# A change to a kernel

A Trainium2 kernel in raw Bass. Each change is traced through the code before it is run; then its result is given, and at the end why.

## The inputs

From the reference program:

~~~python
kernel_name = 'mk_gnn_preln_d1_gnn_r32_f8d3ec'
~~~

The reference program's inputs, by name, type and shape:

~~~text
x: float32 [50000, 128]
src: int32 [25000]
dst: int32 [25000]
L0_gnn_W1_0: float32 [256, 128]
L0_gnn_b1_0: float32 [128]
L0_gnn_W2_0: float32 [128, 128]
L0_gnn_b2_0: float32 [128]
L0_gnn_ln_g0: float32 [128]
L0_gnn_ln_b0: float32 [128]
L0_gnn_W1_1: float32 [256, 128]
L0_gnn_b1_1: float32 [128]
L0_gnn_W2_1: float32 [128, 128]
L0_gnn_b2_1: float32 [128]
L0_gnn_ln_g1: float32 [128]
L0_gnn_ln_b1: float32 [128]
~~~

## The kernel

This version passes the check below. Parts that the changes do not touch are left out, as marked.

~~~python
from contextlib import ExitStack
import concourse.bass as bass
from concourse import mybir
F32 = mybir.dt.float32
BF16 = mybir.dt.bfloat16
I32 = mybir.dt.int32
ALU = mybir.AluOpType
ACT = mybir.ActivationFunctionType
AX = mybir.AxisListType
P = 128
EPS = 1e-5
SLOPE = 0.01
HALO = 8
WIDE = P + 2 * HALO
K = 4
RX = 4
RM = 3
RB = 3
RW = 6
RO = 3
RC = 3
RH = 4
RP = 3
W = 112
PARTS = 3
def build(nc, x, src, dst, weights, out):
    N, D = x.shape
    E = src.shape[0]
    NODE_TILES = -(-N // P)
    ROW = 2 * P
    PAIRS = -(-E // ROW)
    EDGE_TILES = 2 * PAIRS
    NPAD = -(-N // (4 * P)) * 4 * P
    SUM_TILES = NPAD // P + 1
    GROUPS = EDGE_TILES // K
    assert EDGE_TILES % K == 0
    COLS = K * P
    SLOTS = GROUPS * COLS
    SPAN = HALO + ROW + HALO
    NODE_GROUPS = NPAD // COLS
    assert NODE_GROUPS == 2 * GROUPS
    LINE = 16
    LINES = NODE_TILES // LINE + 1
    STARTS = LINES * LINE
    PB, CB = P.bit_length() - 1, LINE.bit_length() - 1
    AHEAD = 448
    LAST = N - P
    h_dram = [nc.dram_tensor(f"h{l}_rows", [NPAD, D], F32, kind="Internal").ap() for l in range(2)]
    sums_dram = nc.dram_tensor("sums_rows", [SUM_TILES * P, D], F32, kind="Internal").ap()
    dst_dram = nc.dram_tensor("dst_lines", [EDGE_TILES, WIDE], F32, kind="Internal").ap()
    count_dram = nc.dram_tensor("counts", [EDGE_TILES, PARTS, P], BF16, kind="Internal").ap()
    b_dram = nc.dram_tensor("b_rows", [SLOTS + P, D + 1], F32, kind="Internal").ap()
    part_dram = nc.dram_tensor("dst_parts", [2, EDGE_TILES, WIDE], BF16, kind="Internal").ap()
    starts_dram = nc.dram_tensor("starts", [STARTS], I32, kind="Internal").ap()
    with ExitStack() as ctx:
        def sb(name, shape, dt=F32):
            return ctx.enter_context(nc.sbuf_tensor(name, shape, dt))
        def sem(name):
            return ctx.enter_context(nc.semaphore(name))
        def per_layer(name):
            return [sem(f"{name}{l}") for l in range(2)]
        e_h1T = sb("e_h1T", [P, GROUPS, COLS])
        h1_flat = e_h1T[:, :, :].rearrange("p g c -> p (g c)")
        def over(g, shape):
            size = 1
            for n in shape[1:]:
                size *= n
            view = h1_flat[0:shape[0], g * COLS:g * COLS + size]
            names = "abc"[0:len(shape) - 1]
            sizes = {name: n for name, n in zip(names, shape[1:])}
            return view.rearrange(f"p ({' '.join(names)}) -> p {' '.join(names)}", **sizes)
        ident = sb("ident", [P, P])
# ... lines 73 to 97 left out
        LINE_OUT = 16 * (3 + PARTS)
# ... lines 99 to 136 left out
        psum = [ctx.enter_context(nc.psum_tensor(f"psum{i}", [P, K, P], F32)) for i in range(8)]
# ... lines 138 to 152 left out
        MASKS = 9
        CONSTS = 11
        COLS_MADE = 2
# ... lines 156 to 189 left out
        NODE_V = [5, 7, 8]
        EDGE_V, EDGE_T = 13, 6
# ... lines 192 to 197 left out
        RT = 4
# ... lines 199 to 204 left out
        e_yT = sb("e_yT", [P, COLS])
        e_zs = sb("e_zs", [P, COLS])
        e_v = sb("e_v", [P, 2, COLS])
        e_yn = sb("e_yn", [P, K, D])
        e_rows = sb("e_rows", [P, RP, K, D + 1])
        w_win = sb("w_win", [P, RW, K, D + 1])
        w_rel = sb("w_rel", [P, RW, K])
        w_oh = sb("w_oh", [P, RH, K, P])
        w_out = sb("w_out", [P, RO, K, D])
        x_ring = [e_x[:, c, 0, :, :] for c in range(RX)] + [w_out[:, c, :, :] for c in range(RO)] + [e_zs[:, :].rearrange("p (k d) -> p k d", k=K)]
        RQ = RX + RO + 1
        n_stats = sb("n_stats", [P, 12, 6])
# ... lines 217 to 226 left out
        n_shift = sb("n_shift", [P, 12])
# ... lines 228 to 230 left out
        rows_out = [sem(f"rows_out_{k}") for k in range(RP)]
        win_in = [sem(f"win_in_{k}") for k in range(RW)]
# ... lines 233 to 239 left out
        z_summed, z_sloped, z_made, hid_made = per_layer("z_summed"), sem("z_sloped"), sem("z_made"), per_layer("hid_made")
        m_summed, m_made, same_made = sem("m_summed"), sem("m_made"), per_layer("same_made")
        y_summed, yT_copied = per_layer("y_summed"), per_layer("yT_copied")
        y_turned, y_normed = sem("y_turned"), sem("y_normed")
# ... lines 244 to 247 left out
        nodes_sloped, nodes_raised = sem("nodes_sloped"), sem("nodes_raised")
        rel_made, oh_made = per_layer("rel_made"), per_layer("oh_made")
        placed, nodes_made = per_layer("placed"), sem("nodes_made")
        hi_turned, hi_copied = sem("hi_turned"), sem("hi_copied")
        b_h, b_z, b_m, b_e, b_f, b_p = psum[0], psum[1], psum[2], psum[5], psum[6], psum[7]
        b_y = (psum[3], psum[4])
        def flat(bank):
            return bank[:, :, :].rearrange("p a b -> p (a b)")
        b_line = [flat(b)[:, 0:2 * WIDE] for b in (psum[1], psum[2])]
        def wait_apart(eng, semaphore, value):
            eng.wait_ge(semaphore, value)
            eng.sem_inc(waited, 1)
        def sp_general(sp):
            def node_step(k, base, n):
                table = x if k == 0 else sums_dram
                sp.dma_start(g_rows[:, 0, :], table[bass.ds(base, P), :]).then_inc(node_in[k], 16)
                if k == 2:
                    sp.dma_start(g_x[:, :], x[bass.ds(base, P), :]).then_inc(node_in[k], 16)
                wait_apart(sp, node_vector[k], NODE_V[k] * n + NODE_V[k])
                target = (h_dram[0], h_dram[1], out)[k]
                sp.dma_start(target[bass.ds(base, P), :], g_node[:, 4, :]).then_inc(node_out[k], 16)
                wait_apart(sp, node_out[k], 16 * n + 16)
            sp.wait_ge(weights_made, 1)
# ... lines 271 to 280 left out
        def pool_general(pool):
# ... lines 282 to 285 left out
            for l in range(2):
                pool.wait_ge(node_out[l], 16 * NODE_TILES)
                pool.wait_ge(sums_zeroed, 16 * (l + 1))
                with pool.Fori(0, EDGE_TILES) as t:
                    wait_apart(pool, edge_vector[l], EDGE_V * t + 7)
                    for c, table in enumerate((h_dram[l][0:N, :], h_dram[l][0:N, :], sums_dram)):
                        pool.indirect_dma_start(g_rows[:, c, :], None, table,
                                                bass.IndirectOffsetOnAxis(g_idx[:, c:c + 1], 0)).then_inc(edge_in[l], 16)
                    wait_apart(pool, edge_vector[l], EDGE_V * t + EDGE_V)
                    pool.indirect_dma_start(sums_dram, bass.IndirectOffsetOnAxis(g_idx[:, 2:3], 0),
                                            g_msg[:, 1, :], None).then_inc(edge_out[l], 16)
                    wait_apart(pool, edge_out[l], 16 * t + 16)
        def scalar_general(act):
            act.wait_ge(weights_made, 1)
            for k in range(3):
                with act.Fori(0, NODE_TILES) as n:
                    act.wait_ge(node_vector[k], NODE_V[k] * n + 2)
                    nc.scalar.activation(g_root[:, 0:1], g_mean[:, 1:2], ACT.Sqrt,
                                         bias=eps_col[:, 0:1]).then_inc(node_root[k], 1)
        def vector_general(dve):
            dve.wait_ge(blanks_made, 4)
            def node_steps(k, n, steps):
                def step(ins):
                    steps[0] += 1
                    ins.then_inc(node_vector[k], 1)
                    wait_apart(dve, node_vector[k], NODE_V[k] * n + steps[0])
# ... lines 312 to 331 left out
                def step(ins):
                    count[0] += 1
                    ins.then_inc(edge_vector[l], 1)
                    wait_apart(dve, edge_vector[l], EDGE_V * t + count[0])
# ... lines 336 to 367 left out
        def tensor_general(pe):
            for l in range(2):
                with pe.Fori(0, EDGE_TILES) as t:
                    def after(dve_steps):
                        pe.wait_ge(edge_vector[l], EDGE_V * t + dve_steps)
                    after(1)
                    nc.tensor.transpose(psum[0][:, 0, :], g_key[:, :], ident[:, :]).then_inc(edge_tensor[l], 1)
                    pe.wait_ge(edge_in[l], 48 * t + 48)
                    for c in range(2):
# ... lines 377 to 380 left out
                    nc.tensor.matmul(psum[2][:, 0, :], g_hT[:, 1, :], w1[l][:, 1, :], start=False,
                                     stop=True).then_inc(edge_tensor[l], 1)
                    after(10)
                    nc.tensor.transpose(psum[3][:, 0, :], g_hid[:, 1, :], ident[:, :]).then_inc(edge_tensor[l], 1)
                    after(11)
                    nc.tensor.matmul(psum[4][:, 0, :], g_hidT[:, :], w2[l][:, :], start=True,
                                     stop=True).then_inc(edge_tensor[l], 1)
                    after(12)
                    nc.tensor.matmul(psum[5][:, 0, :], g_same[:, 0, :], g_msg[:, 0, :], start=True,
                                     stop=True).then_inc(edge_tensor[l], 1)
        R0, R1 = 6, 4
        LINE_AHEAD = 0
        STEPS = (GROUPS + R0 + 4, GROUPS + R1 + 5)
        def active(g):
            return 0 <= g < GROUPS
        def uses(g, ring):
            return g // ring + 1
        def in_layer(l, g, ring, total):
            return uses(g, ring) + (len(range(g % ring, total, ring)) if l == 1 else 0)
        def need(eng, semaphore, count):
            if count > 0:
                eng.wait_ge(semaphore, count)
        def load_nodes(eng, to, w, signal):
            first = w * COLS
            if first + COLS <= N:
                eng.dma_start(to[:, :, :], x[first:first + COLS, :].rearrange("(j p) d -> p j d", p=P)).then_inc(signal, 16)
            else:
                whole = (N - first) // P
                for j in range(whole):
                    eng.dma_start(to[:, j, :], x[first + j * P:first + (j + 1) * P, :]).then_inc(signal, 16)
                eng.dma_start(to[0:N % P, whole, :], x[N - N % P:N, :]).then_inc(signal, 16)
        def loads_of(w):
            first = w * COLS
            return 16 if first + COLS <= N else 16 * ((N - first) // P + 1)
        def store_nodes(eng, l, w):
            first = w * COLS
            signal, rows = (stored[0][w % RO], w_out[:, w % RO, :, :]) if l == 0 else (stored[1][w % RQ], x_ring[w % RQ])
            if l == 0 or first + COLS <= N:
                eng.dma_start((h_dram[1], out)[l][first:first + COLS, :].rearrange("(j p) d -> p j d", p=P), rows).then_inc(signal, 16)
            else:
                whole = (N - first) // P
                eng.dma_start(out[first:first + whole * P, :].rearrange("(j p) d -> p j d", p=P), rows[:, 0:whole, :]).then_inc(signal, 16)
                eng.dma_start(out[N - N % P:N, :], rows[0:N % P, whole, :]).then_inc(signal, 16)
        def all_stored(l, slot):
            ring = (RO, RQ)[l]
            return 16 * len(range(slot, NODE_GROUPS, ring)) + (16 if l == 1 and slot == (NODE_GROUPS - 1) % ring else 0)
        def line_parts(b):
            return e_line[0:2, b % RB, :, :].rearrange("p k c -> p (k c)").bitcast(BF16)[:, 0:K * WIDE]
        def windows(u):
            return range(2 * u, 2 * u + 2) if active(u) else ()
        def store_rows(eng, l, r):
            eng.wait_ge(rows_made[l], r + 1)
            eng.dma_start(b_dram[r * COLS:(r + 1) * COLS, :].rearrange("(k p) d -> p k d", p=P),
                          e_rows[:, r % RP, :, :]).then_inc(rows_out[r % RP], 16)
        def sp_fast(sp):
            starts = [sp.alloc_register(f"start_{j}") for j in range(K)]
            def load_line(l, b):
                need(sp, same_made[0] if l == 0 else line_spread, b - RB + 1)
                if l == 1 and b < RB:
                    sp.wait_ge(same_made[0], GROUPS)
                if l == 0:
                    sp.dma_start(e_line[:, b % RB, :, :].rearrange("p k c -> p (k c)"),
                                 dst_dram[b * K:(b + 1) * K, :].rearrange("k c -> (k c)").partition_broadcast(P)).then_inc(line_in[b % RB], 16)
                else:
                    sp.dma_start(line_parts(b), part_dram[:, b * K:(b + 1) * K, :].rearrange("h k c -> h (k c)")).then_inc(line_in[b % RB], 16)
            def load_count(l, q):
                if q >= RC:
                    if l == 0:
                        sp.wait_ge(y_summed[0], max(q - RC, 1))
                    else:
                        sp.wait_ge(m_finished, q - RC + 1)
                elif l == 1:
                    sp.wait_ge(y_summed[0], GROUPS)
                tiles = count_dram[q * K:(q + 1) * K, :, :]
                if l == 0:
                    sp.dma_start(e_count[0:PARTS, q % RC, :].rearrange("c (k i) -> c k i", k=K), tiles.rearrange("k c i -> c k i")).then_inc(count_in[q % RC], 16)
                else:
                    sp.dma_start(e_count[:, q % RC, 0:P], tiles.rearrange("k c i -> (k c) i")).then_inc(count_in[q % RC], 16)
            def load_windows(l, u):
                last = min(u + 1, GROUPS - 1)
                for q in range(max(last - RP + 1, 0), last + 1):
                    sp.wait_ge(rows_out[q % RP], 16 * in_layer(l, q, RP, GROUPS))
                for w in windows(u):
                    need(sp, placed[l], w - RW + 1)
                    if l == 1 and w < RW:
                        sp.wait_ge(placed[0], NODE_GROUPS)
                    sp.load(starts, start_row[0:1, w * K:(w + 1) * K])
                    for j in range(K):
                        at = sp.snap(starts[j], min_val=0, max_val=E)
                        sp.dma_start(w_win[0:W, w % RW, j, :], b_dram[bass.ds(at, W), :]).then_inc(win_in[w % RW], 16)
            sp.wait_ge(parts_cast, 1)
            for h in range(2):
                halves = part_dram[h, :, :].rearrange("(p a) c -> p a c", a=2)
                for a in range(2):
                    sp.dma_start(halves[:, a, :], part_rows[h][:, a * P:a * P + WIDE]).then_inc(parts_out, 16)
            for s in range(-2, STEPS[0] + 1):
                if s == 4:
                    sp.wait_ge(consts_made, 1)
                    for k in range(K):
                        sp.dma_start(b2_block[k * PARTS:(k + 1) * PARTS, k, :], bias_rows[:, 1, :]).then_inc(block_out, 16)
                    sp.dma_start(w_win[W:W + 1, :, :, 0:D].rearrange("p w k d -> p (w k) d"), const_rows[0:1, 0, :].unsqueeze(1).to_broadcast([1, RW * K, D])).then_inc(const_out, 16)
                if active(s + LINE_AHEAD):
                    load_line(0, s + LINE_AHEAD)
                if active(s - 1):
                    load_count(0, s - 1)
                for w in windows(s - R0 - 5):
                    sp.wait_ge(nodes_made, w + 1)
                    store_nodes(sp, 0, w)
                if active(s - R0 - 2):
                    load_windows(0, s - R0 - 2)
                if active(s - R0):
                    store_rows(sp, 0, s - R0)
            for s in range(-2, STEPS[1] + 1):
                if active(s + 2):
                    load_line(1, s + 2)
                if active(s - 2):
                    load_count(1, s - 2)
                if s == -2:
                    sp.wait_ge(parts_out, 64)
                    sp.wait_ge(placed[0], NODE_GROUPS)
                    sp.dma_start(w_win[W:W + 1, :, :, 0:D].rearrange("p w k d -> p (w k) d"), const_rows[0:1, 1, :].unsqueeze(1).to_broadcast([1, RW * K, D])).then_inc(const_out, 16)
                if active(s - R1 - 2):
                    load_windows(1, s - R1 - 2)
            for slot in range(RQ):
                sp.wait_ge(stored[1][slot], all_stored(1, slot))
        def gather_first(pool, g):
            for k in range(K):
                c = g * K + k
                pool.indirect_dma_start(e_x[:, g, 0, k, :], None, x, bass.IndirectOffsetOnAxis(first_dst[:, c:c + 1], 0)).then_inc(xi_in[g], 16)
            if g == 0:
                pool.wait_ge(first_src_in, 16)
            for k in range(K):
                c = g * K + k
                pool.indirect_dma_start(e_x[:, g, 1, k, :], None, x, bass.IndirectOffsetOnAxis(first_src[:, c:c + 1], 0)).then_inc(xj_in[g], 16)
        def gather(pool, l, g):
            table = x if l == 0 else h_dram[1][0:N, :]
            slot = g % RX
            if l == 0:
                need(pool, normed, g - RX + 1)
                need(pool, i_normed, g - RX + 1)
                for k in range(K):
                    pool.indirect_dma_start(e_x[:, slot, 0, k, :], None, table,
                                            bass.IndirectOffsetOnAxis(dst_idx[:, g * K + k:g * K + k + 1], 0)).then_inc(xi_in[slot], 16)
            else:
                need(pool, z_made, g - RX + 1)
                if g < RX:
                    pool.wait_ge(normed, GROUPS)
            for k in range(K):
                pool.indirect_dma_start(e_x[:, slot, 1, k, :], None, table,
                                        bass.IndirectOffsetOnAxis(src_cols[:, g * K + k:g * K + k + 1], 0)).then_inc(xj_in[slot], 16)
        def pool_fast(pool):
            for g in range(RX, GROUPS):
                gather(pool, 0, g)
            for slot in range(RO):
                pool.wait_ge(stored[0][slot], all_stored(0, slot))
            for s in range(-2, STEPS[1] + 1):
                if active(s + 2):
                    gather(pool, 1, s + 2)
                for w in windows(s - R1 - 5):
                    pool.wait_ge(nodes_made, NODE_GROUPS + w + 1)
                    pool.wait_ge(x_in[w % RQ], 16 * uses(w, RQ) + loads_of(w) - 16)
                    pool.tensor_tensor(x_ring[w % RQ], t_ring[w % RT], x_ring[w % RQ], ALU.add).then_inc(nodes_raised, 1)
        def columns(s):
            lo = 0 if active(s - 5) else 4
            hi = 12 if active(s) else 4
            return lo, hi
        norms = [s for s in range(STEPS[0]) if columns(s)[0] < columns(s)[1]]
        def scalar_fast(act):
            def take_nodes(w):
                act.wait_ge(placed[0], w + 1)
                if w >= RO:
                    act.wait_ge(stored[0][w % RO], 16 * uses(w - RO, RO))
                nc.scalar.activation(w_out[:, w % RO, :, :], b_p[:, :, :], ACT.Copy).then_inc(nodes_made, 1)
            def raise_nodes(w):
                act.wait_ge(placed[1], w + 1)
                act.wait_ge(nodes_made, NODE_GROUPS + max(w - 1, 0))
                nc.scalar.activation(e_v[:, w % 2, :], flat(b_p), ACT.Copy).then_inc(nodes_sloped, 1)
            def mark_last(l, r):
                if r >= RP:
                    act.wait_ge(rows_out[r % RP], 16 * in_layer(l, r - RP, RP, GROUPS))
                elif l == 1:
                    act.wait_ge(rows_out[r], 16 * len(range(r, GROUPS, RP)))
                return nc.scalar.activation(e_rows[:, r % RP, :, D], last_cols[:, r * K:(r + 1) * K], ACT.Copy)
            for s in range(STEPS[0]):
# ... lines 565 to 572 left out
                if active(g2):
                    act.wait_ge(m_summed, g2 + 1)
                    need(act, y_summed[0], g2 - RM + 1)
                    nc.scalar.activation(e_m[:, g2 % RM, :, :], b_m[:, :, :], ACT.Copy).then_inc(m_made, 1)
                if active(g1):
                    act.wait_ge(hj_turned, g1 + 1)
                    need(act, z_summed[0], g1)
                    nc.scalar.activation(e_hT[:, 1, :], flat(b_h), ACT.Relu).then_inc(hj_copied, 1)
                if active(t):
                    act.wait_ge(y_summed[0], t + 1)
                    need(act, y_turned, t)
                    nc.scalar.activation(e_yT[:, :], flat(b_y[t % 2]), ACT.Copy).then_inc(yT_copied[0], 1)
                if active(g1):
                    act.wait_ge(hi_turned, g1 + 1)
                    nc.scalar.activation(e_hT[:, 0, :], flat(b_h), ACT.Relu).then_inc(hi_copied, 1)
                if s in norms:
                    lo, hi = columns(s)
                    c = norms.index(s)
                    act.wait_ge(vars_made, c + 1)
                    need(act, inv_made[0], c)
                    nc.scalar.activation(n_root[:, lo:hi], n_var[:, lo:hi], ACT.Sqrt, bias=eps_col[:, 0:1],
                                         scale=1.0 / D).then_inc(rooted[0], 1)
                for w in windows(u)[0:1]:
                    take_nodes(w)
                if active(n):
                    act.wait_ge(shift_made, norms.index(s) + 1)
                    need(act, n_turned, n)
                    for k in range(K):
                        last = nc.scalar.activation(e_yn[:, k, :], b_e[:, k, :], ACT.Identity, bias=n_shift[:, k:k + 1],
                                                    scale=n_inv[:, k:k + 1])
                    last.then_inc(y_normed, 1)
                if active(g1):
                    act.wait_ge(z_summed[0], g1 + 1)
                    need(act, hid_made[0], g1)
                    nc.scalar.activation(e_zs[:, :], flat(b_z), ACT.Identity, bias=slope_b1[:, 0:1], scale=SLOPE).then_inc(z_sloped, 1)
                if active(r):
                    mark_last(0, r)
                    act.wait_ge(rows_summed, r + 1)
                    nc.scalar.activation(e_rows[:, r % RP, :, 0:D], b_f[:, :, :], ACT.Copy).then_inc(rows_made[0], 1)
                if active(n):
                    act.wait_ge(n_turned, n + 1)
                    need(act, leaked, n)
                    nc.scalar.activation(e_v[:, 0, :], flat(b_f), ACT.Identity, bias=high_b[:, 0:1], scale=vec_col[:, 2:3])
                    nc.scalar.activation(e_v[:, 1, :], flat(b_f), ACT.Identity, bias=low_b[:, 0:1],
                                         scale=slope_g[:, 0:1]).then_inc(scaled, 1)
                for w in windows(u)[1:2]:
                    take_nodes(w)
            def load_x(w):
                if w >= RQ:
                    act.wait_ge(stored[1][w % RQ], 16 * uses(w - RQ, RQ))
                elif w < RX:
                    act.wait_ge(i_normed, GROUPS)
                elif w < RX + RO:
                    act.wait_ge(stored[0][w - RX], all_stored(0, w - RX))
                else:
                    act.wait_ge(hid_made[0], GROUPS)
                load_nodes(act, x_ring[w % RQ], w, x_in[w % RQ])
            for s in range(STEPS[1] + 1):
# ... lines 631 to 646 left out
                if active(t):
                    act.wait_ge(y_summed[1], t + 1)
                    need(act, m_finished, t)
                    if t == 0:
                        act.wait_ge(y_turned, GROUPS)
                    nc.scalar.activation(e_yT[:, :], flat(b_y[t % 2]), ACT.Copy).then_inc(yT_copied[1], 1)
                if active(y):
                    act.wait_ge(squared, y + 1)
# ... lines 655 to 661 left out
        def vector_fast(dve):
            def one_hot(l, w):
                dve.wait_ge(win_in[w % RW], 64 * in_layer(l, w, RW, NODE_GROUPS))
                need(dve, placed[l], w - RH + 1)
                if l == 1 and w < RH:
                    dve.wait_ge(placed[0], NODE_GROUPS)
                nc.vector.tensor_scalar(w_rel[0:W, w % RW, :], w_win[0:W, w % RW, :, D], group_neg[0:W, w:w + 1], None,
                                        ALU.add).then_inc(rel_made[l], 1)
                dve.wait_ge(rel_made[l], w + 1)
                nc.vector.tensor_tensor(w_oh[0:W, w % RH, :, :], node_iota[0:W, :, :],
                                        w_rel[0:W, w % RW, :].unsqueeze(2).to_broadcast([W, K, P]), ALU.is_equal).then_inc(oh_made[l], 1)
            def same(l, m):
                if l == 0:
# ... lines 675 to 691 left out
                def step(ins):
                    hands[0] += 1
                    ins.then_inc(row_hand, 1)
                    dve.wait_ge(row_hand, hands[0])
# ... lines 696 to 715 left out
            for s in range(STEPS[0]):
# ... lines 717 to 721 left out
                    dve.wait_ge(xi_in[s % RX], 64 * uses(s, RX))
                    dve.wait_ge(xj_in[s % RX], 64 * uses(s, RX))
                    for c in range(2):
                        for k in range(K):
                            of_x = nc.vector.bn_stats(n_stats[:, 4 + 4 * c + k, :], e_x[:, s % RX, c, k, :])
                    of_x.then_inc(stats_made, 1)
                if active(n):
                    dve.wait_ge(y_turned, n + 1)
                    for k in range(K):
                        of_y = nc.vector.bn_stats(n_stats[:, k, :], b_e[:, k, :])
                    of_y.then_inc(stats_made, 1)
                if lo < hi:
                    c = norms.index(s)
                    dve.wait_ge(stats_made, min(s + 1, GROUPS) + max(n + 1, 0))
                    nc.vector.tensor_tensor(n_gap[:, lo:hi], n_stats[:, lo:hi, 1], n_stats[:, lo:hi, 4], ALU.subtract)
                    nc.vector.tensor_tensor(n_sum[:, lo:hi], n_stats[:, lo:hi, 1], n_stats[:, lo:hi, 4], ALU.add)
                    nc.vector.tensor_tensor(n_part[:, lo:hi], n_stats[:, lo:hi, 2], n_stats[:, lo:hi, 5], ALU.add).then_inc(sums_made, 1)
                    dve.wait_ge(sums_made, c + 1)
                    nc.vector.scalar_tensor_tensor(n_gap2[:, lo:hi], n_gap[:, lo:hi], D / 4.0, n_gap[:, lo:hi], ALU.mult,
# ... lines 741 to 744 left out
                if active(v):
                    dve.wait_ge(scaled, v + 1)
                    if v == 0:
                        dve.wait_ge(parts_out, 64)
                    nc.vector.tensor_tensor(e_h1T[:, v, :], e_v[:, 0, :], e_v[:, 1, :], ALU.max).then_inc(leaked, 1)
                if active(g2):
                    same(0, g2)
                if lo < hi:
                    dve.wait_ge(rooted[0], c + 1)
                    if active(n - 1):
                        dve.wait_ge(y_normed, n)
                    if active(g1):
                        dve.wait_ge(i_normed, s)
# ... lines 758 to 770 left out
                if active(g1):
                    dve.wait_ge(z_sloped, g1 + 1)
                    need(dve, m_summed, g1)
                    nc.vector.scalar_tensor_tensor(e_hidT[:, :], flat(b_z), vec_col[:, 0:1], e_zs[:, :], ALU.add,
                                                   ALU.max).then_inc(hid_made[0], 1)
            def leaky_nodes(w):
                dve.wait_ge(nodes_sloped, w + 1)
                need(dve, nodes_raised, w - RT + 1)
                if w == 0:
                    dve.wait_ge(z_summed[0], GROUPS)
                p_all = e_v[:, w % 2, :].rearrange("p (k d) -> p k d", k=K)
                nc.vector.scalar_tensor_tensor(t_ring[w % RT], p_all, SLOPE, p_all, ALU.mult, ALU.max).then_inc(nodes_made, 1)
            for s in range(STEPS[1]):
                n, o, u = s - R1, s - R1 - 3, s - R1 - 5
# ... lines 785 to 795 left out
                if active(s):
                    dve.wait_ge(z_summed[1], s + 1)
                    dve.wait_ge(xj_in[s % RX], 64 * in_layer(1, s, RX, GROUPS))
                    need(dve, hid_made[1], s)
                    if s == 0:
                        dve.wait_ge(m_summed, GROUPS)
                    nc.vector.tensor_tensor(z_rows[:, :, :], b_h[:, :, :], e_x[:, s % RX, 1, :, :], ALU.add).then_inc(z_made, 1)
                    dve.wait_ge(z_made, s + 1)
                    need(dve, y_summed[1], s - RM + 1)
                    if s == 0:
                        dve.wait_ge(y_summed[0], GROUPS)
                    nc.vector.scalar_tensor_tensor(e_m[:, s % RM, :, :], z_rows[:, :, :], SLOPE, z_rows[:, :, :],
                                                   ALU.mult, ALU.max).then_inc(hid_made[1], 1)
                    same(1, s)
                for w in windows(o):
                    one_hot(1, w)
        def tensor_fast(pe):
            def place(l, w):
                pe.wait_ge(oh_made[l], w + 1)
                if l == 0:
                    need(pe, nodes_made, w)
                    if w == 0:
                        pe.wait_ge(const_out, 16)
                else:
                    need(pe, nodes_sloped, w)
                    if w == 0:
                        pe.wait_ge(nodes_made, NODE_GROUPS)
                        pe.wait_ge(const_out, 32)
                for j in range(K):
                    last = nc.tensor.matmul(b_p[:, j, :], w_oh[0:W + 1, w % RH, j, :], w_win[0:W + 1, w % RW, j, 0:D], start=True,
                                            stop=True)
                last.then_inc(placed[l], 1)
            def sum_same(l, y, made):
                def add_same(g, k, lo, hi, bank, at, stop):
                    return nc.tensor.matmul(flat(b_y[bank % 2])[:, at:at + hi - lo], e_m[:, g % RM, k, :], e_same[:, g % RM, k, lo:hi],
                                            start=False, stop=stop)
                need(pe, yT_copied[l], y - 1)
                if l == 1 and y < 2:
                    pe.wait_ge(yT_copied[0], GROUPS)
                if l == 0:
                    if y == 0:
                        pe.wait_ge(consts_made, 1)
                    pe.wait_ge(count_in[y % RC], 16 * uses(y, RC))
                    nc.tensor.matmul(flat(b_y[y % 2]), bias_rows[:, 0, :], e_count[0:PARTS, y % RC, :], start=True, stop=False)
                else:
                    nc.tensor.matmul(flat(b_y[y % 2]), zero_row[0:1, 0:P], zero_row[0:1, :], start=True, stop=False)
                pe.wait_ge(made, y + 1)
                pe.wait_ge(same_made[l], y + 1)
                if y:
                    add_same(y, 0, 0, HALO, y - 1, COLS - HALO, True).then_inc(y_summed[l], 1)
                add_same(y, 0, HALO, WIDE, y, 0, False)
                if y:
                    add_same(y - 1, K - 1, WIDE - HALO, WIDE, y, 0, False)
                for k in range(1, K - 1):
                    add_same(y, k, 0, WIDE, y, k * P - HALO, False)
                last = add_same(y, K - 1, 0, WIDE - HALO, y, (K - 1) * P - HALO, y == GROUPS - 1)
                if y == GROUPS - 1:
                    last.then_inc(y_summed[l], 1)
            for s in range(STEPS[0]):
                g1, g2, y, t, n, r, u = s - 1, s - 2, s - 3, s - 4, s - 5, s - R0, s - R0 - 4
                if active(g2):
                    need(pe, m_made, g2)
                    pe.wait_ge(hid_made[0], g2 + 1)
                    for k in range(K):
                        last = nc.tensor.matmul(b_m[:, k, :], e_hidT[:, k * P:k * P + P], w2[0][:, :], start=True, stop=True)
                    last.then_inc(m_summed, 1)
                if active(g1):
                    pe.wait_ge(normed, g1 + 1)
# ... lines 864 to 866 left out
                    last.then_inc(hj_turned, 1)
                if active(y):
                    sum_same(0, y, m_made)
                if active(g1):
                    pe.wait_ge(i_normed, g1 + 1)
                    pe.wait_ge(hj_copied, g1 + 1)
                    for k in range(K):
                        last = nc.tensor.transpose(b_h[:, k, :], e_n[:, 0, k, :], ident[:, :])
                    last.then_inc(hi_turned, 1)
                for w in windows(u)[0:1]:
                    place(0, w)
                if active(g1):
                    need(pe, hid_made[0], g1)
                    nc.tensor.matmul(flat(b_z), w1[0][:, 1, :], e_hT[:, 1, :], start=True, stop=False)
                    pe.wait_ge(hi_copied, g1 + 1)
                    nc.tensor.matmul(flat(b_z), w1d[0][:, :], e_hT[:, 0, :], start=False, stop=True).then_inc(z_summed[0], 1)
                if active(r):
                    pe.wait_ge(leaked, r + 1)
                    need(pe, rows_made[0], r)
                    for k in range(K):
                        last = nc.tensor.matmul(b_f[:, k, :], e_h1T[:, r, k * P:k * P + P], w1[1][:, 1, :], start=True, stop=True)
                    last.then_inc(rows_summed, 1)
                for w in windows(u)[1:2]:
                    place(0, w)
                if active(n):
                    pe.wait_ge(y_normed, n + 1)
                    need(pe, rows_made[0], n)
                    for k in range(K):
                        last = nc.tensor.transpose(b_f[:, k, :], e_yn[:, k, :], ident[:, :])
                    last.then_inc(n_turned, 1)
                if active(t):
                    pe.wait_ge(yT_copied[0], t + 1)
                    need(pe, y_normed, t)
                    for k in range(K):
                        last = nc.tensor.transpose(b_e[:, k, :], e_yT[:, k * P:k * P + P], ident[:, :])
                    last.then_inc(y_turned, 1)
            for s in range(STEPS[1]):
                y, t, u = s - 1, s - 3, s - R1 - 4
                if active(s):
                    pe.wait_ge(line_in[s % RB], 16 * in_layer(1, s, RB, GROUPS))
                    need(pe, same_made[1], s)
                    if s == 0:
                        pe.wait_ge(m_made, GROUPS)
                        pe.wait_ge(hid_made[0], GROUPS)
                    for h in range(2):
                        last = nc.tensor.matmul(b_line[h], part_weights[:, :], line_parts(s)[:, h * 2 * WIDE:(h + 1) * 2 * WIDE], start=True, stop=True)
                    last.then_inc(line_spread, 1)
                    need(pe, z_made, s)
                    if s == 0:
                        pe.wait_ge(hi_copied, GROUPS)
                        pe.wait_ge(leaked, GROUPS)
                    for k in range(K):
                        last = nc.tensor.matmul(b_h[:, k, :], e_h1T[:, s, k * P:k * P + P], w1d[1][:, :], start=True, stop=True)
                    last.then_inc(z_summed[1], 1)
                for w in windows(u)[0:1]:
                    place(1, w)
                if active(t):
                    need(pe, rows_made[1], t)
                    if t == 0:
                        pe.wait_ge(y_normed, GROUPS)
                    pe.wait_ge(count_in[t % RC], 16 * in_layer(1, t, RC, GROUPS))
                    if t == 0:
                        pe.wait_ge(block_out, 16 * K)
                    nc.tensor.matmul(flat(b_e), e_count[:, t % RC, 0:P], b2_block[:, :, :].rearrange("p k d -> p (k d)"), start=True, stop=False)
                    pe.wait_ge(yT_copied[1], t + 1)
                    for k in range(K):
                        last = nc.tensor.matmul(b_e[:, k, :], e_yT[:, k * P:k * P + P], w2c[:, :], start=False, stop=(k == K - 1))
# ... lines 934 to 1065 left out
            def step(ins):
                hands[0] += 1
                ins.then_inc(hand, 1)
                dve.wait_ge(hand, hands[0])
# ... lines 1070 to 1182 left out
def kernel(x, src, dst, L0_gnn_W1_0, L0_gnn_b1_0, L0_gnn_W2_0, L0_gnn_b2_0, L0_gnn_ln_g0, L0_gnn_ln_b0,
# ... lines 1184 to 1192 left out
    for name, a in given.items():
        a = _np.ascontiguousarray(a)
        arrays[f"in_{name}"] = a
        aps[name] = nc.dram_tensor(f"in_{name}", a.shape, mybir.dt.from_np(a.dtype), kind="ExternalInput").ap()
    out = nc.dram_tensor("out", list(aps["x"].shape), F32, kind="ExternalOutput").ap()
# ... lines 1198 to 1202 left out
~~~

## The check

Each version is built for the chip and then run in the instruction-level simulator with its race detector on. The run must end, and the outputs must be finite and agree with the reference within bounds. A version can fail by a data race, a semaphore race, a deadlock, NaN or inf, wrong values, a read of memory that it has not written, or a refusal by the build. The simulator fills memory that was never written with NaN and refuses most reads of bytes that still belong to an earlier tile.

## Change 1, to the kernel above

~~~diff
--- before.py
+++ after.py
@@ -254,6 +254,10 @@
         def flat(bank):
             return bank[:, :, :].rearrange("p a b -> p (a b)")
         b_line = [flat(b)[:, 0:2 * WIDE] for b in (psum[1], psum[2])]
+        def b_turn(g):
+            return b_e if g < GROUPS - 2 else (b_m, b_h)[g - (GROUPS - 2)]
+        def b_place(l, w):
+            return b_z if l == 0 and w >= NODE_GROUPS - 6 and w % 2 else b_p
         def wait_apart(eng, semaphore, value):
             eng.wait_ge(semaphore, value)
             eng.sem_inc(waited, 1)
@@ -391,6 +395,10 @@
         R0, R1 = 6, 4
         LINE_AHEAD = 0
         STEPS = (GROUPS + R0 + 4, GROUPS + R1 + 5)
+        ACT_ROWS = GROUPS - 4
+        ACT_WINDOWS = GROUPS - 2
+        OWN_BANK = GROUPS - 2
+        LATE = GROUPS + 2
         def active(g):
             return 0 <= g < GROUPS
         def uses(g, ring):
@@ -432,8 +440,24 @@
             eng.wait_ge(rows_made[l], r + 1)
             eng.dma_start(b_dram[r * COLS:(r + 1) * COLS, :].rearrange("(k p) d -> p k d", p=P),
                           e_rows[:, r % RP, :, :]).then_inc(rows_out[r % RP], 16)
+        def rows_landed(eng, l, u):
+            last = min(u + 1, GROUPS - 1)
+            for q in range(max(last - RP + 1, 0), last + 1):
+                eng.wait_ge(rows_out[q % RP], 16 * in_layer(l, q, RP, GROUPS))
+        def load_window(eng, starts, l, w):
+            need(eng, placed[l], w - RW + 1)
+            if l == 1 and w < RW:
+                eng.wait_ge(placed[0], NODE_GROUPS)
+            eng.load(starts, start_row[0:1, w * K:(w + 1) * K])
+            for j in range(K):
+                at = eng.snap(starts[j], min_val=0, max_val=E)
+                eng.dma_start(w_win[0:W, w % RW, j, :], b_dram[bass.ds(at, W), :]).then_inc(win_in[w % RW], 16)
         def sp_fast(sp):
             starts = [sp.alloc_register(f"start_{j}") for j in range(K)]
+            def load_windows(l, u):
+                rows_landed(sp, l, u)
+                for w in windows(u)[0:1 if l == 0 and u >= ACT_WINDOWS else 2]:
+                    load_window(sp, starts, l, w)
             def load_line(l, b):
                 need(sp, same_made[0] if l == 0 else line_spread, b - RB + 1)
                 if l == 1 and b < RB:
@@ -456,18 +480,6 @@
                     sp.dma_start(e_count[0:PARTS, q % RC, :].rearrange("c (k i) -> c k i", k=K), tiles.rearrange("k c i -> c k i")).then_inc(count_in[q % RC], 16)
                 else:
                     sp.dma_start(e_count[:, q % RC, 0:P], tiles.rearrange("k c i -> (k c) i")).then_inc(count_in[q % RC], 16)
-            def load_windows(l, u):
-                last = min(u + 1, GROUPS - 1)
-                for q in range(max(last - RP + 1, 0), last + 1):
-                    sp.wait_ge(rows_out[q % RP], 16 * in_layer(l, q, RP, GROUPS))
-                for w in windows(u):
-                    need(sp, placed[l], w - RW + 1)
-                    if l == 1 and w < RW:
-                        sp.wait_ge(placed[0], NODE_GROUPS)
-                    sp.load(starts, start_row[0:1, w * K:(w + 1) * K])
-                    for j in range(K):
-                        at = sp.snap(starts[j], min_val=0, max_val=E)
-                        sp.dma_start(w_win[0:W, w % RW, j, :], b_dram[bass.ds(at, W), :]).then_inc(win_in[w % RW], 16)
             sp.wait_ge(parts_cast, 1)
             for h in range(2):
                 halves = part_dram[h, :, :].rearrange("(p a) c -> p a c", a=2)
@@ -483,12 +495,14 @@
                     load_line(0, s + LINE_AHEAD)
                 if active(s - 1):
                     load_count(0, s - 1)
+                if active(s - R0 - 2) and s - R0 - 2 >= ACT_WINDOWS:
+                    load_windows(0, s - R0 - 2)
                 for w in windows(s - R0 - 5):
                     sp.wait_ge(nodes_made, w + 1)
                     store_nodes(sp, 0, w)
-                if active(s - R0 - 2):
+                if active(s - R0 - 2) and s - R0 - 2 < ACT_WINDOWS:
                     load_windows(0, s - R0 - 2)
-                if active(s - R0):
+                if active(s - R0) and s - R0 < ACT_ROWS:
                     store_rows(sp, 0, s - R0)
             for s in range(-2, STEPS[1] + 1):
                 if active(s + 2):
@@ -546,11 +560,16 @@
             return lo, hi
         norms = [s for s in range(STEPS[0]) if columns(s)[0] < columns(s)[1]]
         def scalar_fast(act):
+            starts = [act.alloc_register(f"act_start_{j}") for j in range(K)]
             def take_nodes(w):
                 act.wait_ge(placed[0], w + 1)
                 if w >= RO:
                     act.wait_ge(stored[0][w % RO], 16 * uses(w - RO, RO))
-                nc.scalar.activation(w_out[:, w % RO, :, :], b_p[:, :, :], ACT.Copy).then_inc(nodes_made, 1)
+                nc.scalar.activation(w_out[:, w % RO, :, :], b_place(0, w)[:, :, :], ACT.Copy).then_inc(nodes_made, 1)
+                late = w - 2 * (ACT_WINDOWS - 2)
+                if late >= 0 and late < 2:
+                    rows_landed(act, 0, GROUPS - 1)
+                    load_window(act, starts, 0, 2 * (ACT_WINDOWS + late) + 1)
             def raise_nodes(w):
                 act.wait_ge(placed[1], w + 1)
                 act.wait_ge(nodes_made, NODE_GROUPS + max(w - 1, 0))
@@ -592,13 +611,13 @@
                     need(act, inv_made[0], c)
                     nc.scalar.activation(n_root[:, lo:hi], n_var[:, lo:hi], ACT.Sqrt, bias=eps_col[:, 0:1],
                                          scale=1.0 / D).then_inc(rooted[0], 1)
-                for w in windows(u)[0:1]:
+                for w in windows(u)[0:1 if s < LATE else 0]:
                     take_nodes(w)
                 if active(n):
                     act.wait_ge(shift_made, norms.index(s) + 1)
                     need(act, n_turned, n)
                     for k in range(K):
-                        last = nc.scalar.activation(e_yn[:, k, :], b_e[:, k, :], ACT.Identity, bias=n_shift[:, k:k + 1],
+                        last = nc.scalar.activation(e_yn[:, k, :], b_turn(n)[:, k, :], ACT.Identity, bias=n_shift[:, k:k + 1],
                                                     scale=n_inv[:, k:k + 1])
                     last.then_inc(y_normed, 1)
                 if active(g1):
@@ -609,13 +628,15 @@
                     mark_last(0, r)
                     act.wait_ge(rows_summed, r + 1)
                     nc.scalar.activation(e_rows[:, r % RP, :, 0:D], b_f[:, :, :], ACT.Copy).then_inc(rows_made[0], 1)
+                    if r >= ACT_ROWS:
+                        store_rows(act, 0, r)
                 if active(n):
                     act.wait_ge(n_turned, n + 1)
                     need(act, leaked, n)
                     nc.scalar.activation(e_v[:, 0, :], flat(b_f), ACT.Identity, bias=high_b[:, 0:1], scale=vec_col[:, 2:3])
                     nc.scalar.activation(e_v[:, 1, :], flat(b_f), ACT.Identity, bias=low_b[:, 0:1],
                                          scale=slope_g[:, 0:1]).then_inc(scaled, 1)
-                for w in windows(u)[1:2]:
+                for w in windows(u)[1 if s < LATE else 0:2]:
                     take_nodes(w)
             def load_x(w):
                 if w >= RQ:
@@ -728,7 +749,7 @@
                 if active(n):
                     dve.wait_ge(y_turned, n + 1)
                     for k in range(K):
-                        of_y = nc.vector.bn_stats(n_stats[:, k, :], b_e[:, k, :])
+                        of_y = nc.vector.bn_stats(n_stats[:, k, :], b_turn(n)[:, k, :])
                     of_y.then_inc(stats_made, 1)
                 if lo < hi:
                     c = norms.index(s)
@@ -813,7 +834,9 @@
             def place(l, w):
                 pe.wait_ge(oh_made[l], w + 1)
                 if l == 0:
-                    need(pe, nodes_made, w)
+                    need(pe, nodes_made, w if b_place(0, w - 1) is b_place(0, w) else w - 1)
+                    if b_place(0, w) is b_z:
+                        pe.wait_ge(hid_made[0], GROUPS)
                     if w == 0:
                         pe.wait_ge(const_out, 16)
                 else:
@@ -822,7 +845,7 @@
                         pe.wait_ge(nodes_made, NODE_GROUPS)
                         pe.wait_ge(const_out, 32)
                 for j in range(K):
-                    last = nc.tensor.matmul(b_p[:, j, :], w_oh[0:W + 1, w % RH, j, :], w_win[0:W + 1, w % RW, j, 0:D], start=True,
+                    last = nc.tensor.matmul(b_place(l, w)[:, j, :], w_oh[0:W + 1, w % RH, j, :], w_win[0:W + 1, w % RW, j, 0:D], start=True,
                                             stop=True)
                 last.then_inc(placed[l], 1)
             def sum_same(l, y, made):
@@ -851,6 +874,16 @@
                 last = add_same(y, K - 1, 0, WIDE - HALO, y, (K - 1) * P - HALO, y == GROUPS - 1)
                 if y == GROUPS - 1:
                     last.then_inc(y_summed[l], 1)
+            def turn_sums(t):
+                pe.wait_ge(yT_copied[0], t + 1)
+                if t < OWN_BANK:
+                    need(pe, y_normed, t)
+                else:
+                    pe.wait_ge(m_made, GROUPS)
+                    pe.wait_ge(hi_copied, GROUPS)
+                for k in range(K):
+                    last = nc.tensor.transpose(b_turn(t)[:, k, :], e_yT[:, k * P:k * P + P], ident[:, :])
+                last.then_inc(y_turned, 1)
             for s in range(STEPS[0]):
                 g1, g2, y, t, n, r, u = s - 1, s - 2, s - 3, s - 4, s - 5, s - R0, s - R0 - 4
                 if active(g2):
@@ -873,8 +906,9 @@
                     for k in range(K):
                         last = nc.tensor.transpose(b_h[:, k, :], e_n[:, 0, k, :], ident[:, :])
                     last.then_inc(hi_turned, 1)
-                for w in windows(u)[0:1]:
-                    place(0, w)
+                if s < LATE:
+                    for w in windows(u)[0:1]:
+                        place(0, w)
                 if active(g1):
                     need(pe, hid_made[0], g1)
                     nc.tensor.matmul(flat(b_z), w1[0][:, 1, :], e_hT[:, 1, :], start=True, stop=False)
@@ -886,20 +920,22 @@
                     for k in range(K):
                         last = nc.tensor.matmul(b_f[:, k, :], e_h1T[:, r, k * P:k * P + P], w1[1][:, 1, :], start=True, stop=True)
                     last.then_inc(rows_summed, 1)
-                for w in windows(u)[1:2]:
-                    place(0, w)
+                if s < LATE:
+                    for w in windows(u)[1:2]:
+                        place(0, w)
+                if active(t) and t >= OWN_BANK:
+                    turn_sums(t)
                 if active(n):
                     pe.wait_ge(y_normed, n + 1)
                     need(pe, rows_made[0], n)
                     for k in range(K):
                         last = nc.tensor.transpose(b_f[:, k, :], e_yn[:, k, :], ident[:, :])
                     last.then_inc(n_turned, 1)
-                if active(t):
-                    pe.wait_ge(yT_copied[0], t + 1)
-                    need(pe, y_normed, t)
-                    for k in range(K):
-                        last = nc.tensor.transpose(b_e[:, k, :], e_yT[:, k * P:k * P + P], ident[:, :])
-                    last.then_inc(y_turned, 1)
+                if active(t) and t < OWN_BANK:
+                    turn_sums(t)
+                if s >= LATE:
+                    for w in windows(u):
+                        place(0, w)
             for s in range(STEPS[1]):
                 y, t, u = s - 1, s - 3, s - R1 - 4
                 if active(s):
@@ -908,6 +944,8 @@
                     if s == 0:
                         pe.wait_ge(m_made, GROUPS)
                         pe.wait_ge(hid_made[0], GROUPS)
+                        pe.wait_ge(y_normed, GROUPS)
+                        pe.wait_ge(nodes_made, NODE_GROUPS)
                     for h in range(2):
                         last = nc.tensor.matmul(b_line[h], part_weights[:, :], line_parts(s)[:, h * 2 * WIDE:(h + 1) * 2 * WIDE], start=True, stop=True)
                     last.then_inc(line_spread, 1)
~~~

### Trace

1. The diff in order.
 - `b_turn(g)`: group G-2 uses b_m (psum[2]), group G-1 uses b_h (psum[0]), earlier groups use b_e. G stands for GROUPS.
 - `b_place(l, w)`: layer 0 windows 2G-5, 2G-3 and 2G-1 use b_z (psum[1]), the others b_p (psum[7]).
 - Constants: ACT_ROWS = G-4, ACT_WINDOWS = G-2, OWN_BANK = G-2, LATE = G+2.
 - `rows_landed` and `load_window` are split out of SP's `load_windows`. SP skips the odd window for u >= G-2, loads those groups before its node stores, and stops storing rows at r = G-4.
 - ACT gets four registers, loads windows 2G-3 and 2G-1 in `take_nodes`, and stores rows G-4 to G-1. From step G+2 both takes come at the end of the step.
 - `bn_stats` and the normalising activations read `b_turn(n)`.
 - PE: `place` gets new waits, `turn_sums` moves ahead of the e_yn transposes for the last two groups, and late places move to the step's end. Layer 1 gains two waits.

2. b_m for turn G-2. PE reaches it at s = G+2. Could b_m still hold a message sum? The last one is g2 = G-1, issued at s = G+1 and read by ACT with `.then_inc(m_made, 1)`. `pe.wait_ge(m_made, GROUPS)` covers that reader, and PE's own earlier write is in order.

3. b_h for turn G-1, at s = G+3. Its last layer 0 contents are the hi transposes of g1 = G-1 at s = G, read by the activation that increments hi_copied. `pe.wait_ge(hi_copied, GROUPS)` covers it. The hj read comes earlier on the same ACT queue.

4. Does the dropped `need(pe, y_normed, t)` matter for t >= G-2? It protected b_e from being overwritten before bn_stats and the activation had read it. Turn G-2 writes b_m while group G-3 may still occupy b_e, and turn G-1 writes b_h while G-2 may occupy b_m. The banks are distinct. e_yT is protected separately: ACT's copy has `need(act, y_turned, t)`, and the turn has `pe.wait_ge(yT_copied[0], t + 1)`.

5. Can the earlier turn block PE? At s = G+2, t = G-2 needs yT_copied[0] >= G-1. ACT needs y_summed[0] >= G-1, which PE issues in `sum_same(0, G-1, m_made)` earlier in that step, and y_turned >= G-2, from step G+1. At s = G+3 the copy needs y_summed G and y_turned G-1, both already issued. ACT's copy precedes its normalisation in the step, so no cycle forms.

6. Reuse in layer 1. b_line writes psum[1] and psum[2], and the next matmuls write b_h. Before them, at s == 0, stand `pe.wait_ge(y_normed, GROUPS)` and `pe.wait_ge(nodes_made, NODE_GROUPS)`. The last y_normed follows DVE's bn_stats through shift_made, so both readers of b_m and b_h are done. nodes_made = 2G covers the takes out of b_z. The first layer 1 nodes_made increment needs placed[1], later on PE, so it cannot fill the count.

7. b_z for places. Window 2G-5 has u = G-3, s = G+7. Old readers are ACT (z_sloped) and DVE, which waits for z_sloped and increments hid_made[0]. `pe.wait_ge(hid_made[0], GROUPS)` covers both.

8. The alternating bank wait by hand.
 - w = 2G-6: previous 2G-7 is b_p, same bank, waits nodes_made >= 2G-6, so take 2G-7 is done.
 - w = 2G-5: b_z, waits 2G-6.
 - w = 2G-4: b_p, waits 2G-5, so take 2G-6, the last reader of b_p, is done.
 - w = 2G-3: b_z, waits 2G-4, so take 2G-5 is done.
 - w = 2G-1: waits 2G-2, so take 2G-3 is done.
 The Trainium skill's PSUM page makes a collision a matter of bank and quadrant. PE writes one bank while ACT reads the other, which is allowed.

9. Rows stored from ACT. Rings: r = G-4 uses slot (G-4)%3, last stored as G-7 by SP. `mark_last` waits rows_out for r-RP before rewriting the slot, so two DMAs never share one count in flight, across the change of issuer too. `store_rows` waits rows_made[0] >= r+1 before issuing, so the engine's own writes have completed. SP stores only r < G-4, so each row is stored once.

10. Windows loaded by ACT. Take 2G-8 gives late = 0 and loads 2*(G-2)+1 = 2G-3. Take 2G-7 gives late = 1 and loads 2G-1. SP's `[0:1]` loads 2G-4 and 2G-2. All windows are loaded once.
 Slot of 2G-3: its previous user is 2G-9, and the need is placed >= 2G-8. ACT already waited placed >= 2G-7. Slot of 2G-1: its previous user is 2G-7, and the need is placed >= 2G-6, also met. placed follows the DVE one-hot reads and the four earlier DMAs, so win_in gets its next 64 alone.

11. Are the b_dram rows landed for ACT? `rows_landed(act, 0, G-1)` waits rows G-3, G-2 and G-1, one per ring slot, and each slot's count includes its earlier stores. ACT issued row G-1 at s = G+5, before take 2G-8 at s = G+6. The wait is on a DMA already issued.

12. Who writes start_row before `act.load`? The writer is in lines left out. ACT has waited placed[0] >= 2G-7, which follows win_in, which follows DMAs that SP issued after reading start_row. ACT is therefore behind whatever ordered SP's reads. That start_row is one whole load is not printed.

13. SP order at the tail. At s = G+6 SP loads 2G-4: rows_landed needs row G-1, issued by ACT at s = G+5, and placed >= 2G-9, reached by PE step G+5. ACT's takes up to G+4 need stores to 2G-14, done by SP step G+4. At s = G+7 SP loads 2G-2 before storing group G-4. It needs window 2G-8 placed, which needs take 2G-9, which needs store 2G-12, issued at SP step G+5. Take 2G-7 needs store 2G-10, at SP step G+6. No loop remains.
 One-hots of 2G-3 and 2G-1 wait for ACT loads that depend only on windows up to 2G-7.

14. PE and ACT order of late windows. From G+2 both place after the e_yn transposes and both take after `scaled`. ACT's work ahead of the takes needs only PE work ahead of the places, so the pair matches. At G+1 both use the old order, and u runs on without a gap.

15. b_dram in layer 1. Could new rows overwrite bytes that an ACT window DMA still reads? Layer 1 gathers wait for all layer 0 node stores, behind nodes_made 2G, placed 2G and win_in. The edge sums follow those gathers, so the reads are finished.

16. Legality. ACT-issued DMAs with a register offset are HWDGE from the SBUF/DRAM side, and the Trainium skill's DMA page allows ACT as issuer. ACT and DVE read fp32 PSUM in b_m, b_h and b_z, all [P, K, P] banks of 2 KiB. No SBUF is added.

17. Weighing. No fault was found. The riskiest access is the pair of ACT window loads sharing w_win, win_in and start_row with SP; `need(eng, placed[l], w - RW + 1)` and `rows_landed` close it. The next is layer 1's reuse of the borrowed banks, closed by the waits on y_normed and nodes_made. The residue is in unprinted lines. The forecast is a pass.

Verdict before the run: it passes the check (chance of passing: 86 in 100).

### Result

The version passed the check. It also gave the right result on a Trainium2 chip.

## Why change 1 passed

A near version deadlocked:

~~~text
DeadlockException: Deadlock detected!
simulate(): machine quiescent with 6 timeline(s) still parked — deadlock:
  Core 0: ACT waits for PE, PE waits for ACT.
  The program has branches, so an instruction said to be still to come may never run.
  Core 0: ACT is stuck at I-11367 (EventSemaphore, just before kernel.py:568): placed0 (Sem247) is 82 and must be >= 83. PE I-21138 (Matmult, kernel.py:848) would add 1, but comes 9 instructions after I-21128, where PE is stuck; 15 more instructions would add to it.
[cut]
~~~

From that version to this one:

~~~diff
--- before.py
+++ after.py
@@ -612,5 +612,5 @@
                     nc.scalar.activation(n_root[:, lo:hi], n_var[:, lo:hi], ACT.Sqrt, bias=eps_col[:, 0:1],
                                          scale=1.0 / D).then_inc(rooted[0], 1)
-                for w in windows(u)[0:1]:
+                for w in windows(u)[0:1 if s < LATE else 0]:
                     take_nodes(w)
                 if active(n):
@@ -637,5 +637,5 @@
                     nc.scalar.activation(e_v[:, 1, :], flat(b_f), ACT.Identity, bias=low_b[:, 0:1],
                                          scale=slope_g[:, 0:1]).then_inc(scaled, 1)
-                for w in windows(u)[1:2]:
+                for w in windows(u)[1 if s < LATE else 0:2]:
                     take_nodes(w)
             def load_x(w):
~~~

The easiest place to break is the order of takes and places in the late layer 0 steps. From `s >= LATE`, PE issues both places after the e_yn transposes, which stand behind `pe.wait_ge(y_normed, n + 1)`. ACT must therefore finish its normalising activations before it waits in `take_nodes`. The slices `[0:1 if s < LATE else 0]` and `[1 if s < LATE else 0:2]` ensure that by moving both takes to the end of ACT's step.

The near version kept `[0:1]`. ACT stuck with placed0 at 82, needing 83, which is take 82. One increment from I-21138 and 15 more would bring it to 98. If 98 is NODE_GROUPS, then GROUPS is 49, u is 41 and s is 51, exactly LATE. ACT waited there before incrementing y_normed for n = 46. PE, stuck at I-21128, likely waited for y_normed to reach 47, ahead of place 82. The printed part of the message names no semaphore for PE, so that half is likely.

The rule comes from the code and the message: on in-order queues, a wait must not precede the increment that its partner needs first.

The borrowed banks are held by the `m_made`, `hi_copied` and `hid_made[0]` waits, and at layer 1's start by `y_normed` and `nodes_made`. The change also ran correctly on the chip.

The trace in hindsight. Step 14 decided it: it paired late places after the e_yn transposes with late takes after `scaled`, the order whose absence deadlocked the near version. It gave that in general terms and did not run the first late step, where take 82 sits. Step 13 checked the SP side, and steps 2 to 8 the borrowed banks. 

Step 12 rested on left-out lines for the writer of `start_row`, and step 15 relied on unprinted layer 1 row code. The pass shows no fault in either on the simulated run, and the chip result was right.

To carry over. When places on PE are moved behind a wait for ACT within a step, run the first step of the new order by hand and check that ACT's matching takes moved behind the increment PE waits for.
